# A change to a kernel

A Trainium2 kernel in raw Bass. Each change is traced through the code before it is run; then its result is given, and at the end why.

## The inputs

From the reference program:

~~~python
kernel_name = 'mk_adaln_d2_jaxref_r8_7bc368'
~~~

The reference program's inputs, by name, type and shape:

~~~text
L0_attn_hidden_states: float32 [1, 2048, 128]
L0_attn_q_w: float32 [1024, 128]
L0_attn_k_w: float32 [256, 128]
L0_attn_v_w: float32 [256, 128]
L0_attn_o_w: float32 [128, 1024]
L0_attn_dw_r: float32 [128, 1, 7]
L0_attn_pw_r: float32 [128, 128]
L0_attn_dw_i: float32 [128, 1, 7]
L0_attn_pw_i: float32 [128, 128]
L0_attn_gate_w: float32 [128, 128]
L0_attn_alpha_raw: float32 [1]
L0_ffn_w1_w: float32 [512, 128]
L0_ffn_w1_s: float32 [512]
L0_ffn_w2_w: float32 [512, 128]
L0_ffn_w2_s: float32 [512]
L0_ffn_h1_w: float32 [512, 512]
L0_ffn_h1_s: float32 [512]
L0_ffn_h2_w: float32 [512, 512]
L0_ffn_h2_s: float32 [512]
L0_ffn_w3_w: float32 [128, 512]
L0_ffn_w3_s: float32 [128]
L0_c: float32 [1, 128]
L0_wmod: float32 [128, 768]
L1_attn_qkv_w: float32 [384, 128]
L1_attn_qkv_b: float32 [384]
L1_attn_fc_w: float32 [128, 128]
L1_attn_fc_b: float32 [128]
L1_ffn_rw1: float32 [128, 512]
L1_ffn_rb1: float32 [512]
L1_ffn_rw2: float32 [512, 8]
L1_ffn_rb2: float32 [8]
L1_ffn_W1: float32 [8, 128, 512]
L1_ffn_b1: float32 [8, 512]
L1_ffn_W2: float32 [8, 512, 128]
L1_ffn_b2: float32 [8, 128]
L1_c: float32 [1, 128]
L1_wmod: float32 [128, 768]
~~~

## The kernel

This version passes the check below. Parts that the changes do not touch are left out, as marked.

~~~python
from collections import namedtuple
from contextlib import ExitStack
import numpy as np
import concourse.bass as bass
from concourse import mybir
F32 = mybir.dt.float32
F32R = mybir.dt.float32r
BF16 = mybir.dt.bfloat16
ALU = mybir.AluOpType
ACT = mybir.ActivationFunctionType
AX = mybir.AxisListType.X
P = 128
TOK = 2048
NT = TOK // P
TB = TOK // 512
C = 64
NCH = TOK // C
M = C // 2 + 1
KL = 4
NH_ = M - KL
KS = 7
HEADS, KV, HD = 16, 4, 64
FF = 512
FB = FF // P
H1, D1 = 16, 8
G4 = 4
HG = H1 // G4
# ... lines 28 to 34 stand in the diff
SPECTRAL = [("qw", 1024), ("kw", 256), ("vw", 256), ("ow", 1024), ("dw_r", KS), ("dw_i", KS), ("pw_r", 128),
            ("pw_i", 128), ("gate_w", 128), ("alpha", 1)]
FFN = [("w1", 512), ("w2", 512), ("h1", 2048), ("h2", 2048), ("w3", 512), ("s1", 4), ("s2", 4), ("hs1", 4),
       ("hs2", 4), ("s3", 1)]
ATTN = [("kw1", 512), ("qw1", 512), ("vw1", H1 * VW), ("vb1", H1 * VW), ("kb1", HG), ("qb1", HG), ("fc", 128),
        ("fcb", 1)]
MOE = [("rw1", 512), ("rb1", 4), ("rw2", 32), ("rb2", 8), ("ew1", EXP * FF), ("eb1", EXP * FB),
       ("ew2", EXP * FF), ("eb2", 128)]
def width(pack):
    return sum(n for _, n in pack)
SEMS = """x_in consts_in mods_in spectral_in ffn_in attn_in moe_in silu_sig silu_ready mod_ready vec stats ln_var ln_std
ln_z zT_ready hT_ready hT_first hT_second w_first w_second w2_split e_first e_second af_ready ah_ready bh_ready bf_ready hb_free diag_ready bcast_ready bcast_copied dft_ready spec_copied dc_ready qkv_ready q_copied
# ... lines 47 to 54 stand in the diff
    with ExitStack() as ctx:
        def sb(name, shape, dt=F32, where=ctx):
            return where.enter_context(nc.sbuf_tensor(name, shape, dt))
        sem = namedtuple("Semaphores", SEMS)(*[ctx.enter_context(nc.semaphore(n)) for n in SEMS])
        ps = ctx.enter_context(nc.psum_tensor("ps", [P, 8, 512], F32))
        x = sb("x", [P, NT, P])
        z = sb("z", [P, NT, P])
        hT = sb("hT", [P, TOK])
        CW = sb("CW", [P, width(CONSTS)])
        AW = sb("AW", [P, width(ATTN)])
        MW = sb("MW", [P, width(MOE)])
        st = sb("st", [P, NT, 6])
        mv = sb("mv", [P, NT, 2])
        ve = sb("ve", [P, NT])
        sd = sb("sd", [P, NT])
        rstd = sb("rstd", [P, NT])
        silu = sb("silu", [P, 2])
        modv = sb("modv", [P, 12])
        gsgn = sb("gsgn", [P, 4])
# ... lines 74 to 86 left out
        kb_lo = sb("kb_lo", [P, HG])
        qb_lo = sb("qb_lo", [P, HG])
        kb_one = sb("kb_one", [P, HG])
        fcbg = sb("fcbg", [P, 1])
        l0 = ExitStack()
        with l0:
            FW = sb("FW", [P, width(FFN)], where=l0)
            spectral = ExitStack()
            with spectral:
# ... lines 96 to 108 left out
                Pn = sb("Pn", [P, 2, G4, P], where=spectral)
                PT = sb("PT", [P, 2, 512], where=spectral)
                smax = sb("smax", [P, 2, G4], where=spectral)
                ssum = sb("ssum", [P, 2, G4], where=spectral)
                srcp = sb("srcp", [P, 2, G4], where=spectral)
                OT = sb("OT", [P, 8, 2, P], where=spectral)
                lowt = sb("lowt", [P, 2, NCH, KL], where=spectral)
            hT0 = [sb(f"hT0_{i}", [P, TOK], F32R, where=l0) for i in range(2)]
            w1_ = [sb(f"w1_{i}", [P, 2, FF], F32R, where=l0) for i in range(2)]
            h1_ = [sb(f"h1_{i}", [P, FB * FF], F32R, where=l0) for i in range(2)]
            h2_ = [sb(f"h2_{i}", [P, FB * FF], F32R, where=l0) for i in range(2)]
            tanh_t = sb("tanh_t", [P, 2, 512], where=l0)
            ug = sb("ug", [P, 2, 512], where=l0)
            af = sb("af", [P, 2, 512], where=l0)
            bf = sb("bf", [P, 2, 512], where=l0)
            act_a = [sb(f"act_a{i}", [P, FB, 512], F32R, where=l0) for i in range(2)]
            act_b = [sb(f"act_b{i}", [P, FB, 512], F32R, where=l0) for i in range(2)]
            act_c = sb("act_c", [P, FB, 512], where=l0)
            w3t = sb("w3t", [P, 4, P], where=l0)
        l1 = ExitStack()
        with l1:
            Ks = sb("Ks", [P, HG, TOK], F32R, where=l1)
            Qs = sb("Qs", [P, HG, TOK], F32R, where=l1)
# ... lines 132 to 138 stand in the diff
            mhi = sb("mhi", [P, 16], F32R, where=l1)
            mT = sb("mT", [8, 512], F32R, where=l1)
            U = sb("U", [P, 512], where=l1)
            rden = sb("rden", [P, 4, G4], where=l1)
        l2 = ExitStack()
        with l2:
            hT1 = [sb(f"hT1_{i}", [P, TOK], F32R, where=l2) for i in range(2)]
            rw1_ = [sb(f"rw1_{i}", [P, FF], F32R, where=l2) for i in range(2)]
            ew1_ = [sb(f"ew1_{i}", [P, EXP * FF], F32R, where=l2) for i in range(2)]
            OnT = sb("OnT", [P, 2, 512], where=l2)
            yT = sb("yT", [P, 2, 512], where=l2)
            rh = sb("rh", [P, FB, 512], where=l2)
            eh = sb("eh", [P, 2, FB, 512], where=l2)
            scT = sb("scT", [8, 512], where=l2)
            sc = sb("sc", [P, 4, 8], where=l2)
            cmp = sb("cmp", [P, 4, 8, 8], where=l2)
            tie = sb("tie", [P, 4, 8, 8], where=l2)
            rank = sb("rank", [P, 4, 8], where=l2)
# ... lines 157 to 161 left out
        def columns(tensor, pack):
            at, views = 0, {}
            for name, n in pack:
                views[name] = tensor[:, at:at + n]
                at += n
            return views
        cw, dw_, sw, fw, aw, mw = (columns(t, p) for t, p in ((CW, CONSTS), (DW, MODS), (SW, SPECTRAL), (FW, FFN),
                                                              (AW, ATTN), (MW, MOE)))
        ident = cw["ident"]
        def wide(ap, shape, axis):
            return ap.unsqueeze(axis).broadcast_to(shape)
        def bank(n):
            return ps[:, n, :]
        def tiles4(ap):
            return ap.rearrange("p (t d) -> p t d", t=4)
        def cols(i, size):
            return slice(i * size, (i + 1) * size) if isinstance(i, int) else bass.ts(i, size)
        def due(count):
# ... lines 180 to 196 stand in the diff
        early = 5
        def between(slot):
            total = len(stacks) - early + NT // 2
            lo, hi_ = early + total * slot // 32, early + total * (slot + 1) // 32
            n = len(stacks)
            return range(min(lo, n), min(hi_, n)), range(max(lo, n) - n, max(hi_, n) - n)
        groups = [(ri, j) for ri in range(2) for j in range(KV)]
        low_bank = (0, 1, 4, 5)
        mod_cols = modv[:, :].rearrange("p (k three) -> p k three", three=3)
        shift, gate_raw = mod_cols[:, :, 0], mod_cols[:, :, 2]
        block_ = ctx.enter_context(nc.Block())
        @block_.sync
        def _(sp):
            x_tiles = x_in.rearrange("(t p) d -> p t d", p=P)
            for b in range(TB):
                sp.dma_start(x[:, 4 * b:4 * b + 4, :], x_tiles[:, 4 * b:4 * b + 4, :]).then_inc(sem.x_in, 16)
            sp.dma_start(CW[:, :], consts_in).then_inc(sem.consts_in, 16)
            sp.dma_start(FW[:, :], ffn_in).then_inc(sem.ffn_in, 16)
# ... lines 215 to 228 stand in the diff
            for b in range(TB):
                sp.wait_ge(sem.x3_ready, b + 1)
                sp.dma_start(out_tiles[:, 4 * b:4 * b + 4, :], x[:, 4 * b:4 * b + 4, :]).then_inc(sem.out_done, 16)
            sp.wait_ge(sem.out_done, 16 * TB)
        @block_.gpsimd
        def _(pool):
            pool.memset(xhi[:, :, :, 0:KS - 1], 0.0).then_inc(sem.pad_zero, 1)
            pool.memset(Kp[:, :, :, :], 0.0).then_inc(sem.kv_zero, 1)
            pool.wait_ge(sem.mods_in, 16)
            pool.tensor_copy(mrow[:, :], dw_["mask_row"][0:32, :]).then_inc(sem.mask_ready, 1)
            pool.tensor_copy(mcol[:, :], dw_["mask_col"][0:32, :]).then_inc(sem.mask_ready, 1)
            pool.wait_ge(sem.x1_ready, TB)
            pool.wait_ge(sem.ffn_in, 16)
            pool.tensor_copy(h2_[0][:, :], fw["h2"]).then_inc(sem.w2_split, 1)
            pool.wait_ge(sem.w2_split, 1)
            pool.tensor_tensor(h2_[1][:, :], fw["h2"], h2_[0][:, :].bitcast(F32), ALU.subtract) \
                .then_inc(sem.w2_split, 1)
            def fill(qb, hg):
                if not (isinstance(qb, int) and qb == 0):
                    pool.wait_ge(sem.st_ready, 64 * (4 * (qb - 1) + hg + 1))
                pool.tensor_copy(Qb[:, hg, :], Qs[:, hg, cols(qb, 512)]).then_inc(sem.q_filled, 1)
            for hg in range(1, HG):
                pool.wait_ge(sem.kq_done, stacks.index((1, hg, 0)) + 1)
                fill(0, hg)
            pool.wait_ge(sem.kq_done, len(stacks))
            with pool.Fori(1, TB) as qb:
                for hg in range(HG):
                    fill(qb, hg)
        @block_.scalar
        def _(act):
# ... lines 259 to 267 left out
            def ln_out(k):
                for b in range(TB):
                    act.wait_ge(sem.zT_ready, TB * (k - 1) + b + 1)
                    act.activation(hT[:, 512 * b:512 * b + 512], bank(1 + b), ACT.Identity,
                                   bias=modv[:, 3 * k:3 * k + 1], scale=cv[:, k:k + 1]).then_inc(sem.hT_ready, 1)
                    if k != 2:
                        first = (hT0 if k == 1 else hT1)[0]
                        act.activation(first[:, 512 * b:512 * b + 512], bank(1 + b), ACT.Identity,
                                       bias=modv[:, 3 * k:3 * k + 1], scale=cv[:, k:k + 1]) \
# ... lines 277 to 280 left out
            for u in range(8):
                act.wait_ge(sem.dft_ready, u + 1)
                sp_ = spectrum(u % 4)
                act.activation(xhi[:, :, 4 * u:4 * u + 4, KS - 1:], sp_[:, :, :, KL:M], ACT.Identity,
                               scale=cv[:, 0:1]).then_inc(sem.spec_copied, 1)
                act.activation(xlo[:, :, 4 * u:4 * u + 4, :], sp_[:, :, :, 0:KL], ACT.Identity,
                               scale=cv[:, 0:1]).then_inc(sem.spec_copied, 1)
# ... lines 288 to 293 left out
            for half in range(2):
                rows = slice(64 * half, 64 * half + 64)
                act.activation(Kp[rows, :, half::2, :],
                               ps[rows, 0, :].rearrange("p (j r n) -> p r j n", j=2, r=2), ACT.Copy) \
# ... lines 298 to 302 left out
            act.activation(g_sb[:, :], ps[:, 2, 0:NCH], ACT.Sigmoid, scale=1.0 / C).then_inc(sem.g_ready, 1)
            def low_exp(i):
                act.wait_ge(sem.s_sub, i + 1)
                act.activation(Pn[:, i % 2, :, :], Pn[:, i % 2, :, :], ACT.Exp, scale=float(HD) ** -0.5) \
                   .then_inc(sem.s_exp, 1)
            low_exp(0)
            for i, (ri, j) in enumerate(groups):
# ... lines 310 to 314 left out
                rows = slice(64 * (j % 2), 64 * (j % 2) + 64)
                act.activation(OT[rows, 4 * (j // 2):4 * (j // 2) + 4, ri, :],
                               ps[rows, 2 + i % 2, :].rearrange("p (b n) -> p b n", b=4), ACT.Copy) \
# ... lines 318 to 335 left out
            def ffn_gates(tb):
# ... lines 337 to 339 left out
                for fb in range(FB):
                    act.wait_ge(sem.u_ready, 4 * tb + fb + 1)
                    act.activation(tanh_t[:, fb % 2, :], bank(fb % 2), ACT.Tanh, scale=hs[:, fb:fb + 1]) \
# ... lines 343 to 346 left out
            def ffn_b(tb):
                for ob in range(FB):
                    act.wait_ge(sem.h_ready, 8 * tb + ob + 1)
                    act.activation(act_b[0][:, ob, :], bank(4 + ob % 2), ACT.Gelu, scale=fw["hs1"][:, ob:ob + 1]) \
                       .then_inc(sem.bh_ready, 1)
                    if due(4 * tb + ob - 1):
                        act.wait_ge(sem.b_ready, 4 * tb + ob - 1)
                    act.activation(bf[:, ob % 2, :], bank(4 + ob % 2), ACT.Gelu, scale=fw["hs1"][:, ob:ob + 1]) \
                       .then_inc(sem.hb_free, 1)
            def ffn_c(tb):
                for ob in range(FB):
                    act.wait_ge(sem.h_ready, 8 * tb + 4 + ob + 1)
                    act.activation(act_c[:, ob, :], bank(4 + ob % 2), ACT.Gelu, scale=fw["hs2"][:, ob:ob + 1]) \
# ... lines 360 to 363 left out
            ffn_c(0)
            with act.Fori(1, TB - 1) as tb:
                ffn_b(tb)
                ffn_gates(tb + 1)
                ffn_c(tb)
            ffn_b(TB - 1)
            ffn_c(TB - 1)
            ln_std(2)
            ln_out(2)
            act.wait_ge(sem.attn_in, 16)
            for n, (kq, hg, tb) in enumerate(stacks):
                act.wait_ge(sem.kq_ready, n + 1)
                if due(n - 1):
                    act.wait_ge(sem.kq_done, n - 1)
                act.activation(hi[:, n % 2, :], bank(4 + n % 4), ACT.Identity, bias=(kb_lo, qb_lo)[kq][:, hg:hg + 1],
                               scale=cw[("lo_k", "lo_q")[kq]]).then_inc(sem.kq_hi, 1)
                if n == early - 1:
                    act.wait_ge(sem.kq_done, early)
# ... lines 382 to 398 stand in the diff
            with act.Fori(0, TB - 1) as qb:
                for s in range(4, 68):
                    exps(qb, s)
# ... lines 402 to 408 stand in the diff
                act.activation(OnT[:, b % 2, :], bank(b % 2), ACT.Copy).then_inc(sem.oT_copied, 1)
            act.wait_ge(sem.moe_in, 16)
            act.activation(rw1_[0][:, :], mw["rw1"], ACT.Copy).then_inc(sem.e_first, 1)
            def split_experts(e):
                act.activation(ew1_[0][:, e * FF:e * FF + FF], mw["ew1"][:, e * FF:e * FF + FF], ACT.Copy) \
                   .then_inc(sem.e_first, 1)
            fc_in(0)
            for b in range(TB):
                if b + 1 < TB:
                    fc_in(b + 1)
                for e in range(2 * b, 2 * b + 2):
                    split_experts(e)
                act.wait_ge(sem.fc_ready, b + 1)
                if due(b - 1):
                    act.wait_ge(sem.yn_ready, b - 1)
                act.activation(yT[:, b % 2, :], bank(2 + b % 2), ACT.Identity, bias=fcbg[:, 0:1],
                               scale=gv[:, 2:3]).then_inc(sem.fc_copied, 1)
            ln_std(3)
            ln_out(3)
            def moe(tb):
# ... lines 429 to 443 left out
                act.activation(gate[:, :, :], sc[:, :, :], ACT.Exp).then_inc(sem.gate_ready, 1)
# ... lines 445 to 449 left out
            with act.Fori(1, TB) as tb:
                moe(tb)
        @block_.tensor
        def _(pe):
# ... lines 454 to 494 left out
            def low_scores(i):
                ri, j = groups[i]
                if due(i - 3):
                    pe.wait_ge(sem.s_sub, i - 3)
                pe.matmul(bank(low_bank[i % 4]), mrow[:, :], mcol[:, :], start=True, stop=False, skip_group_check=True)
                for b in range(G4):
                    last = pe.matmul(ps[:, low_bank[i % 4], b * P:b * P + P],
                                     QT[:, 4 * (j // 2) + b, ri * P:ri * P + P], Kp[:, ri, j, :],
                                     start=False, stop=(b == G4 - 1), skip_group_check=True)
# ... lines 504 to 507 left out
            for i, (ri, j) in enumerate(groups):
                pe.wait_ge(sem.p_ready, i + 1)
                if due(i - 1):
                    pe.wait_ge(sem.o_copied, i - 1)
                for b in range(G4):
                    last = pe.transpose(ps[:, 2 + i % 2, b * P:b * P + P], Pn[:, i % 2, b, :], ident)
# ... lines 514 to 517 left out
                row = 64 * (j % 2)
                pe.matmul(ps[row:row + 64, 2 + i % 2, :], Vl[:, ri, 64 * j:64 * j + 64], PT[:, i % 2, :],
# ... lines 520 to 525 left out
            for ri in range(2):
                pe.wait_ge(sem.gelu_ready, ri + 1)
                for half in range(2):
                    n = 2 * ri + half
                    pe.matmul(ps[:, 4 + n, 0:16 * NH_], sw[("pw_r", "pw_i")[ri]],
                              cacc[:, ri, 16 * half:16 * half + 16, :].rearrange("p c f -> p (c f)"),
                              start=True, stop=True).then_inc(sem.pw_ready, 1)
            pe.wait_ge(sem.y_ready, 6)
            for b in range(4):
                for i in range(4):
                    t = 4 * b + i
                    last = pe.transpose(ps[:, 1 + b, i * P:i * P + P],
                                        Y[:, 2 * t:2 * t + 2, :].rearrange("p c k -> p (c k)"), ident)
# ... lines 539 to 548 left out
            def z_transposes(k):
                for b in range(TB):
                    pe.wait_ge(sem.ln_z, 17 * k + 1 + 4 * (b + 1))
                    for i in range(4):
                        last = pe.transpose(ps[:, 1 + b, i * P:i * P + P], z[:, 4 * b + i, :], ident)
# ... lines 554 to 565 left out
            def ffn_up(tb):
                v = both(hT0, every, cols(tb, 512))
                for fb in range(FB):
                    if due(4 * tb + fb - 1):
# ... lines 570 to 573 left out
            def ffn_hidden(tb, half):
                src, w, ready = ((act_a, h1_, sem.a_ready), (act_b, h2_, sem.b_ready))[half]
                for ob in range(FB):
                    if due(8 * tb + 4 * half + ob - 1):
                        pe.wait_ge(sem.hb_free, 8 * tb + 4 * half + ob - 1)
# ... lines 579 to 585 left out
            def ffn_down(tb):
                pe.wait_ge(sem.hb_free, 8 * tb + 8)
                if due(tb):
                    pe.wait_ge(sem.w3_scaled, tb)
                for qt in range(4):
                    for fb in range(FB):
                        last = pe.matmul(ps[:, 6, qt * P:qt * P + P], act_c[:, fb, qt * P:qt * P + P],
# ... lines 593 to 602 left out
            with pe.Fori(1, TB - 1) as tb:
# ... lines 604 to 609 left out
            ffn_hidden(TB - 1, 1)
            ffn_down(TB - 1)
            z_transposes(2)
            pe.wait_ge(sem.attn_in, 16)
            def stack(n):
                kq, hg, tb = stacks[n]
                if due(n - 3):
                    pe.wait_ge(sem.kq_done, n - 3)
                pe.matmul(bank(4 + n % 4), aw[("kw1", "qw1")[kq]][:, hg * P:hg * P + P],
                          hT[:, tb * 512:tb * 512 + 512], start=True, stop=True).then_inc(sem.kq_ready, 1)
            def value_tiles(u):
                pe.wait_ge(sem.kq_done, min(len(stacks), len(stacks) - 3 + u))
                if due(u - 3):
                    pe.wait_ge(sem.v_copied, u - 3)
                for i in range(2):
                    t = 2 * u + i
                    last = pe.matmul(ps[:, 4 + u % 4, 256 * i:256 * i + 256], hT[:, t * P:t * P + P], aw["vw1"],
                                     start=True, stop=True)
# ... lines 628 to 665 stand in the diff
                    if due(4 * qb + s // 16):
                        pe.wait_ge(sem.u_copied, 4 * qb + s // 16)
                for g in range(G4):
# ... lines 669 to 706 stand in the diff
            for n in range(early):
                stack(n)
            pe.wait_ge(sem.kq_done, early)
            for k in range(16):
                for half in range(2):
                    nat(0, k, half)
                    some_stacks, some_values = between(2 * k + half)
                    for n in some_stacks:
                        stack(n)
                    for u in some_values:
                        value_tiles(u)
            pe.wait_ge(sem.v_copied, NT // 2)
            for k in range(16, LEAD):
                for pair in range(2):
# ... lines 721 to 727 stand in the diff
                for s in range(4, 68):
# ... lines 729 to 738 stand in the diff
            turn_heads(0)
            for b in range(TB):
                if b + 1 < TB:
                    if due(b):
                        pe.wait_ge(sem.oT_copied, b)
                    turn_heads(b + 1)
                pe.wait_ge(sem.oT_copied, b + 1)
                if due(b - 1):
                    pe.wait_ge(sem.fc_copied, b - 1)
                pe.matmul(bank(2 + b % 2), aw["fc"], OnT[:, b % 2, :], start=True, stop=False)
                pe.matmul(bank(2 + b % 2), ident, hT[:, 512 * b:512 * b + 512], start=False, stop=True) \
                  .then_inc(sem.fc_ready, 1)
                pe.wait_ge(sem.fc_copied, b + 1)
                if due(b - 1):
                    pe.wait_ge(sem.aux_ready, b - 1)
                for i in range(4):
                    last = pe.transpose(ps[:, 4 + b % 2, i * P:i * P + P], yT[:, b % 2, i * P:i * P + P], ident)
                last.then_inc(sem.yn_ready, 1)
# ... lines 757 to 760 left out
            def moe(tb):
                v = both(hT1, every, cols(tb, 512))
                for fb in range(FB):
                    if due(4 * tb + fb - 1):
# ... lines 765 to 767 left out
                if due(tb):
# ... lines 769 to 774 left out
                def up(e):
                    for fb in range(FB):
                        if due(32 * tb + 4 * e + fb - 1):
# ... lines 778 to 781 left out
                def down(e):
                    pe.wait_ge(sem.eh_copied, 32 * tb + 4 * e + 4)
                    if due(4 * (8 * tb + e - 1)):
                        pe.wait_ge(sem.acc_step, 4 * (8 * tb + e - 1))
                    for qt in range(4):
                        for fb in range(FB):
                            col = e * FF + fb * P
                            last = pe.matmul(ps[:, 2 + e % 2, qt * P:qt * P + P],
                                             eh[:, e % 2, fb, qt * P:qt * P + P], mw["ew2"][:, col:col + P],
# ... lines 791 to 794 left out
                for qt in range(4):
                    last = pe.matmul(ps[:, 6, qt * 8:qt * 8 + 8], scT[:, qt * P:qt * P + P], ident[0:8, 0:8],
# ... lines 797 to 801 left out
                for qt in range(4):
                    last = pe.transpose(ps[0:8, 6, qt * P:qt * P + P], gate[:, qt, :], ident)
# ... lines 804 to 806 left out
                for qt in range(4):
                    last = pe.matmul(ps[:, 7, qt * P:qt * P + P], gtT[:, qt * P:qt * P + P], mw["eb2"][0:8, :],
# ... lines 809 to 816 left out
            with pe.Fori(1, TB) as tb:
                moe(tb)
        @block_.vector
        def _(dve):
# ... lines 821 to 882 left out
            def four(ap):
                return wide(ap, [P, G4, P], 2)
            def low_top(i):
                p = i % 2
                s4 = bank(low_bank[i % 4]).rearrange("p (b n) -> p b n", b=G4)
                dve.wait_ge(sem.s_ready, i + 1)
                if due(i - 1):
                    dve.wait_ge(sem.pT_ready, i - 1)
                dve.tensor_reduce(smax[:, p, :], s4, AX, ALU.max).then_inc(sem.s_max, 1)
# ... lines 892 to 894 left out
            for i in range(len(groups)):
# ... lines 896 to 900 left out
                dve.tensor_reduce(ssum[:, p, :], Pn[:, p, :, :], AX, ALU.add).then_inc(sem.s_sum, 1)
# ... lines 902 to 933 left out
            dve.tensor_scalar(diag[:, 0, :], ident, w3g[:, 0:1], None, ALU.mult).then_inc(sem.vec, 1)
            dve.wait_ge(sem.vec, 13)
            dve.tensor_scalar(diag[:, 1, :], ident, gv[:, 3:4], None, ALU.mult).then_inc(sem.diag_ready, 1)
# ... lines 937 to 957 left out
            def second_parts(k):
                first, second = hT0 if k == 1 else hT1
                for b in range(TB):
                    block = slice(512 * b, 512 * b + 512)
                    dve.wait_ge(sem.hT_first, TB * (k // 2) + b + 1)
                    dve.tensor_tensor(second[:, block], hT[:, block], first[:, block].bitcast(F32),
# ... lines 964 to 972 left out
            def ffn_gates(tb):
# ... lines 974 to 977 left out
                for fb in range(FB):
# ... lines 979 to 983 left out
                    if due(n - 2):
# ... lines 985 to 996 left out
            def ffn_out(tb):
                dve.wait_ge(sem.w3_ready, tb + 1)
                if due(tb):
                    dve.wait_ge(sem.x2_ready, tb)
# ... lines 1001 to 1004 left out
                dve.tensor_tensor(xt, xt, w3t[:, :, :], ALU.add).then_inc(sem.x2_ready, 1)
# ... lines 1006 to 1008 left out
            with dve.Fori(1, TB - 1) as tb:
                ffn_b(tb)
                ffn_out(tb - 1)
                ffn_gates(tb + 1)
            ffn_b(TB - 1)
            ffn_out(TB - 2)
            dve.wait_ge(sem.x2_ready, TB - 1)
            for b in range(TB - 1):
                ln_stats(2, b)
            ffn_out(TB - 1)
            dve.wait_ge(sem.x2_ready, TB)
            ln_stats(2, TB - 1)
            ln(2)
            def stack(n):
                kq, hg, tb = stacks[n]
                dve.wait_ge(sem.kq_hi, n + 1)
                dve.scalar_tensor_tensor(out=(Ks, Qs)[kq][:, hg, tb * 512:tb * 512 + 512], in0=bank(4 + n % 4),
                                         scalar=(kb_one, aw["qb1"])[kq][:, hg:hg + 1], in1=hi[:, n % 2, :].bitcast(F32),
                                         op0=ALU.add, op1=ALU.subtract).then_inc(sem.kq_done, 1)
            def value_tiles(u):
# ... lines 1029 to 1043 stand in the diff
                dve.wait_ge(sem.m_step, at + 1)
                dve.tensor_scalar(mhi[:, :], mn[:, :], -1.0, None, ALU.mult).then_inc(sem.m_step, 1)
                dve.wait_ge(sem.m_step, at + 2)
                mn4 = mn[:, :].rearrange("p (q g) -> p q g", g=G4)
                dve.tensor_scalar(m2[:, :, 0:4], mn4, -1.0, None, ALU.mult).then_inc(sem.m_step, 1)
                dve.wait_ge(sem.m_step, at + 3)
                dve.scalar_tensor_tensor(out=m2[:, :, 4:8], in0=mn4, scalar=-1.0,
                                                   in1=mhi[:, :].bitcast(F32).rearrange("p (q g) -> p q g", g=G4),
# ... lines 1052 to 1102 stand in the diff
                for s in range(4, 68):
                    step(qb, s)
            for s in range(4, 64):
                step(TB - 1, s)
            normalise(TB - 1, 4)
            dve.wait_ge(sem.e_first, 1)
            dve.tensor_tensor(rw1_[1][:, :], mw["rw1"], rw1_[0][:, :].bitcast(F32), ALU.subtract) \
               .then_inc(sem.e_second, 1)
            for b in range(TB):
                dve.wait_ge(sem.yn_ready, b + 1)
                xt = x[:, 4 * b:4 * b + 4, :]
                dve.tensor_tensor(xt, tiles4(bank(4 + b % 2)), xt, ALU.add).then_inc(sem.aux_ready, 1)
                dve.wait_ge(sem.aux_ready, b + 1)
                ln_stats(3, b)
                for e in range(2 * b, 2 * b + 2):
                    at = slice(e * FF, e * FF + FF)
                    dve.wait_ge(sem.e_first, e + 2)
                    dve.tensor_tensor(ew1_[1][:, at], mw["ew1"][:, at], ew1_[0][:, at].bitcast(F32), ALU.subtract) \
                       .then_inc(sem.e_second, 1)
            ln(3)
            second_parts(3)
            def moe(tb):
# ... lines 1125 to 1139 left out
                dve.tensor_reduce(rank[:, :, :], cmp[:, :, :, :], AX, ALU.add).then_inc(sem.gt_step, 1)
                dve.wait_ge(sem.gt_step, 13 * tb + 6)
                dve.tensor_reduce(top[:, :], sc[:, :, :], AX, ALU.max).then_inc(sem.gt_step, 1)
# ... lines 1143 to 1150 left out
                dve.tensor_reduce(gs[:, :], gate[:, :, :], AX, ALU.add).then_inc(sem.gt_step, 1)
# ... lines 1152 to 1158 left out
                for e in range(EXP):
# ... lines 1160 to 1164 left out
                    for qt in range(4):
                        dve.scalar_tensor_tensor(out=acc[:, qt, :], in0=ps[:, 2 + e % 2, qt * P:qt * P + P],
                                                 scalar=gate[:, qt, e:e + 1], in1=acc[:, qt, :],
# ... lines 1168 to 1175 left out
            with dve.Fori(1, TB) as tb:
                moe(tb)
def _pack(pack, parts):
    cols = []
    for name, n in pack:
# ... lines 1181 to 1183 left out
        cols.append(full)
    return np.ascontiguousarray(np.concatenate(cols, 1))
def _constants():
# ... lines 1187 to 1196 left out
    row = np.arange(P) % 32 // D1
    return {
        "dft": dft, "idft": idft, "ident": np.eye(P), "ones": np.ones((P, P)),
        "mask_row": (token == blocks), "mask_col": np.tile(np.where(token > blocks, -1e30, 0.0), (1, 4)),
        "before": np.tile(np.tril(np.ones((EXP, EXP)), -1).reshape(1, -1), (P, 1)),
        "lo_q": (row == 1)[:, None], "lo_k": (row == 2)[:, None],
# ... lines 1203 to 1208 left out
def _stack(w):
    out = np.zeros((HG, G4, 32) + w.shape[2:], np.float32)
    for part in range(3):
        out[:, :, part * D1:(part + 1) * D1] = w.reshape((HG, G4) + w.shape[1:])
    return out.reshape((HG, P) + w.shape[2:])
def kernel(**inputs):
# ... lines 1215 to 1219 left out
    q = i["L0_attn_q_w"].reshape(2, 2, G4, HD, P).transpose(0, 2, 1, 3, 4).reshape(HEADS * HD, P)
    o = i["L0_attn_o_w"].reshape(P, 2, 2, G4, HD).transpose(1, 3, 2, 4, 0).reshape(HEADS * HD, P)
# ... lines 1222 to 1265 left out
~~~

## The check

Each version is built for the chip and then run in the instruction-level simulator with its race detector on. The run must end, and the outputs must be finite and agree with the reference within bounds. A version can fail by a data race, a semaphore race, a deadlock, NaN or inf, wrong values, a read of memory that it has not written, or a refusal by the build. The simulator fills memory that was never written with NaN and refuses most reads of bytes that still belong to an earlier tile.

## Change 1, to the kernel above

~~~diff
--- before.py
+++ after.py
@@ -28,7 +28,7 @@
 VW = 16
 EXP = 8
 SCALE1 = float(D1) ** -0.5
-LEAD = 20
+LEAD = 21
 CONSTS = [("ident", 128), ("before", 64), ("ones", 128), ("lo_q", 1), ("lo_k", 1), ("one_rows", 1)]
 MODS = [("c", 2), ("wmod0", 768), ("wmod1", 768), ("dft", 4 * M), ("idft", 128), ("mask_row", 128),
         ("mask_col", 512)]
@@ -47,8 +47,8 @@
 kv_copied kv_zero gate_ready g_ready alpha_ready pad_zero conv_step gelu_ready pw_ready pw_step y_ready
 mask_ready s_ready s_max s_sub s_exp s_sum s_rcp p_ready pT_ready pT_copied o_ready o_copied aT_ready low_step
 yT_ready yT_copied idft_ready x1_ready u_ready t_ready ug_ready a_ready h_ready b_ready w3_ready w3_scaled
-x2_ready kq_ready kq_hi kq_done v_ready v_copied q_filled nat_ready nat_max m_step mT_ready
-mT_copied first_filled mrow_in st_ready exp_done pv_ready u_copied uT_ready u_rcp o_norm oT_ready oT_copied fc_ready
+x2_ready kq_ready kq_hi kq_done v_ready v_copied q_filled bank_ready bank_read m_step
+first_filled mrow_in st_ready exp_done pv_ready u_copied u_zero u_rcp oT_ready oT_copied fc_ready
 fc_copied yn_ready x3_ready rh_ready rh_copied sc_ready sc_copied scT_ready gt_step gtT_ready gtT_copied
 b2_ready acc_step eh_ready eh_copied ey_ready acc_ready out_ready out_done aux_ready""".split()
 def adaln_pair(nc, x_in, consts_in, mods_in, spectral_in, ffn_in, attn_in, moe_in, out):
@@ -132,7 +132,7 @@
             Qb = sb("Qb", [P, HG, 512], F32R, where=l1)
             V = sb("V", [P, NT, H1 * VW], where=l1)
             hi = sb("hi", [P, 2, 512], F32R, where=l1)
-            probs = sb("probs", [P, 8, 512], where=l1)
+            probs = sb("probs", [P, 16, 512], where=l1)
             mx = sb("mx", [P, 2, 4, 4, G4], where=l1)
             mn = sb("mn", [P, 16], where=l1)
             m2 = sb("m2", [P, 4, 8], where=l1)
@@ -180,17 +180,32 @@
             return not isinstance(count, int) or count > 0
         def spectrum(b):
             return ps[:, b, 0:4 * 2 * M].rearrange("p (c r f) -> p r c f", r=2, f=M)
-        turn_kt, rows_kt = 2, 13
-        score_bank, order = [], [4, 5, 7]
-        for n in range(64):
-            lent = any(4 * kt + 3 <= n <= 4 * kt + 6 for kt in (turn_kt, rows_kt))
-            b = next(b for b in order if not (lent and b == 7))
-            order = [o for o in order if o != b] + [b]
-            score_bank.append(b)
+        score_bank = [(4, 5, 7)[n % 3] for n in range(255)] + [5]
+        turn_kt, rows_kt = 2, 12
+        turns = [("nat", k, pair) for k in range(17) for pair in range(2)] + [("rows", 0)] \
+            + [("nat", k, pair) for k in range(17, LEAD) for pair in range(2)]
+        for s in range(256):
+            if 0 < s <= 256 - LEAD:
+                turns.append(("nat", s - 1 + LEAD, 1))
+            if s < 256 - LEAD:
+                turns.append(("nat", s + LEAD, 0))
+            if s % 16 == turn_kt and s > 16:
+                turns.append(("turn", s // 16))
+            if s % 16 == rows_kt and s < 240:
+                turns.append(("rows", s // 16 + 1))
+        turns.append(("turn", 16))
+        turn_at = {t: i for i, t in enumerate(turns)}
+        A_BLOCK = 2 * 64 + 2 * HG
+        def score(n):
+            return bank(score_bank[n % 256])
         def items_since(n):
-            return next(d for d in range(1, 64) if score_bank[(n - d) % 64] == score_bank[n])
-        def last_in_bank_7(kt):
-            return max(n for n in range(4 * kt + 4) if score_bank[n] == 7)
+            return next(d for d in range(1, 256) if score_bank[(n - d) % 256] == score_bank[n % 256])
+        def turn(qb, what, i, *pair):
+            if isinstance(qb, int):
+                return turn_at[(what, (64 if pair else HG) * qb + i) + pair]
+            return A_BLOCK * (qb - 1) + turn_at[(what, (64 if pair else HG) + i) + pair]
+        def turn_bank(what, i, *pair):
+            return 2 * (turn_at[(what, i) + pair] % 2)
         stacks = [(0, 0, tb) for tb in range(TB)] + [(1, 0, 0)] + [(0, 1, tb) for tb in range(TB)] \
             + [(1, hg, 0) for hg in range(1, HG)] + [(0, hg, tb) for hg in range(2, HG) for tb in range(TB)] \
             + [(1, hg, tb) for hg in range(HG) for tb in range(1, TB)]
@@ -215,14 +230,13 @@
             sp.dma_start(AW[:, :], attn_in).then_inc(sem.attn_in, 16)
             sp.dma_start(MW[:, :], moe_in).then_inc(sem.moe_in, 16)
             def put_max(qb, hg):
-                sp.wait_ge(sem.mT_copied, 4 * qb + hg + 1)
+                sp.wait_ge(sem.bank_read, turn(qb, "rows", hg) + 1)
                 for part in range(2):
-                    for g in range(G4):
-                        row = 32 * g + 24 + part
-                        sp.dma_start(Qb[row:row + 1, hg, :].bitcast(F32),
-                                     mT[4 * part + g:4 * part + g + 1, :].bitcast(F32)) \
-                          .then_inc(sem.mrow_in, 16)
-            with sp.Fori(0, TB) as qb:
+                    sp.dma_start(Qb[24 + part:P:32, hg, :].bitcast(F32), mT[4 * part:4 * part + 4, :].bitcast(F32)) \
+                      .then_inc(sem.mrow_in, 16)
+            for hg in range(HG):
+                put_max(0, hg)
+            with sp.Fori(1, TB) as qb:
                 for hg in range(HG):
                     put_max(qb, hg)
             out_tiles = out.rearrange("(t p) d -> p t d", p=P)
@@ -382,17 +396,15 @@
                     act.activation(Qb[:, 0, :], Qs[:, 0, 0:512].bitcast(F32), ACT.Copy).then_inc(sem.first_filled, 1)
             def exps(qb, s):
                 for g in range(G4):
-                    if s % 16 == 0 and g == 2 and not (isinstance(qb, int) and qb == 0 and s < 16):
-                        grp = 4 * qb + s // 16
-                        act.wait_ge(sem.pv_ready, 16 * grp)
-                        act.wait_ge(sem.o_norm, grp)
+                    if s % 16 == 1 and g == 2 and not (isinstance(qb, int) and qb == 0 and s < 16):
+                        act.wait_ge(sem.pv_ready, 16 * (4 * qb + s // 16))
                         act.activation(U[:, :], bank(6), ACT.Copy).then_inc(sem.u_copied, 1)
-                    n = 256 * qb + 4 * s + g
+                    n = 4 * s + g
                     if g == 0:
-                        if due(64 * qb + s - 1):
-                            act.wait_ge(sem.pv_ready, 64 * qb + s - 1)
-                    act.wait_ge(sem.st_ready, n + 1)
-                    act.activation(probs[:, 4 * (s % 2) + g, :], bank(score_bank[4 * (s % 16) + g]), ACT.Exp, scale=SCALE1) \
+                        if due(64 * qb + s - 3):
+                            act.wait_ge(sem.pv_ready, 64 * qb + s - 3)
+                    act.wait_ge(sem.st_ready, 256 * qb + n + 1)
+                    act.activation(probs[:, 4 * (s % 4) + g, :], score(n), ACT.Exp, scale=SCALE1) \
                        .then_inc(sem.exp_done, 1)
             for s in range(4):
                 exps(0, s)
@@ -402,7 +414,6 @@
             for s in range(4, 64):
                 exps(TB - 1, s)
             act.wait_ge(sem.pv_ready, 256)
-            act.wait_ge(sem.o_norm, 16)
             act.activation(U[:, :], bank(6), ACT.Copy).then_inc(sem.u_copied, 1)
             def fc_in(b):
                 act.wait_ge(sem.oT_ready, b + 1)
@@ -628,38 +639,31 @@
                 last.then_inc(sem.v_ready, 1)
             def nat(qb, k, pair):
                 hg, qt, c = k // 16 % 4, k % 16 // 4, k % 4
-                item = 64 * qb + k
                 if pair == 0 and k % 16 == 0:
                     if isinstance(qb, int) and qb == 0 and k == 0:
                         pe.wait_ge(sem.first_filled, 1)
                     else:
                         pe.wait_ge(sem.q_filled, 4 * qb + k // 16)
-                if due(2 * item + pair - 1):
-                    pe.wait_ge(sem.nat_max, 2 * item + pair - 1)
+                at = turn(qb, "nat", k, pair)
+                if due(at - 1):
+                    pe.wait_ge(sem.bank_read, at - 1)
                 for g in (2 * pair, 2 * pair + 1):
                     rows = slice(32 * g, 32 * g + 32)
-                    last = pe.matmul(bank(g), Qb[rows, hg, qt * P:qt * P + P], Ks[rows, hg, c * 512:c * 512 + 512],
-                                     start=True, stop=True)
-                last.then_inc(sem.nat_ready, 1)
+                    last = pe.matmul(bank(turn_bank("nat", k, pair) + g % 2), Qb[rows, hg, qt * P:qt * P + P],
+                                     Ks[rows, hg, c * 512:c * 512 + 512], start=True, stop=True)
+                last.then_inc(sem.bank_ready, 1)
             def max_rows(qb, grp):
                 pe.wait_ge(sem.m_step, 4 * (4 * qb + grp + 1))
-                if due(4 * qb + grp):
-                    pe.wait_ge(sem.o_norm, 4 * qb + grp)
-                    pe.wait_ge(sem.exp_done, 256 * qb + 64 * (grp - 1) + last_in_bank_7(rows_kt) + 1)
+                pe.wait_ge(sem.bank_read, turn(qb, "rows", grp) - 1)
                 for qt in range(4):
-                    last = pe.transpose(ps[0:8, 7, qt * P:qt * P + P], m2[:, qt, :], ident)
-                last.then_inc(sem.mT_ready, 1)
+                    last = pe.transpose(ps[0:8, turn_bank("rows", grp), qt * P:qt * P + P], m2[:, qt, :], ident)
+                last.then_inc(sem.bank_ready, 1)
             def turn_outputs(qb, grp):
                 pe.wait_ge(sem.u_copied, 4 * qb + grp)
-                pe.wait_ge(sem.o_norm, 4 * qb + grp)
-                pe.wait_ge(sem.mT_copied, 4 * qb + grp + 1 if not (isinstance(qb, int) and 4 * qb + grp == 16) else 16)
-                if isinstance(qb, int) and 4 * qb + grp == 16:
-                    pe.wait_ge(sem.exp_done, 1024)
-                else:
-                    pe.wait_ge(sem.exp_done, 256 * qb + 64 * grp + last_in_bank_7(turn_kt) + 1)
+                pe.wait_ge(sem.bank_read, turn(qb, "turn", grp) - 1)
                 for qt in range(4):
-                    last = pe.transpose(ps[:, 7, qt * P:qt * P + P], U[:, qt * P:qt * P + P], ident)
-                last.then_inc(sem.uT_ready, 1)
+                    last = pe.transpose(ps[:, turn_bank("turn", grp), qt * P:qt * P + P], U[:, qt * P:qt * P + P], ident)
+                last.then_inc(sem.bank_ready, 1)
             def values(qb, s):
                 hg, kt = s // 16 % 4, s % 16
                 if kt == 0:
@@ -669,38 +673,32 @@
                     pe.wait_ge(sem.exp_done, 256 * qb + 4 * s + g + 1)
                     col = (4 * hg + g) * VW
                     last = pe.matmul(ps[32 * g:32 * g + VW, 6, :], V[:, kt, col:col + VW],
-                                     probs[:, 4 * (s % 2) + g, :], start=(kt == 0), stop=(kt == 15))
+                                     probs[:, 4 * (s % 4) + g, :], start=(kt == 0), stop=(kt == 15))
                 last.then_inc(sem.pv_ready, 1)
             def step(qb, s):
                 hg, kt = s // 16 % 4, s % 16
-                last_block = isinstance(qb, int) and qb == TB - 1
+                first_block, last_block = (isinstance(qb, int) and qb == b for b in (0, TB - 1))
                 if kt == 0:
-                    pe.wait_ge(sem.mrow_in, 128 * (4 * qb + s // 16 + 1))
-                first = isinstance(qb, int) and qb == 0 and s == 0
+                    pe.wait_ge(sem.mrow_in, 32 * (4 * qb + s // 16 + 1))
                 def scores(g):
-                    n = 4 * kt + g
-                    free = 256 * qb + 4 * s + g - items_since(n) + 1
+                    n = 4 * s + g
+                    free = 256 * qb + n - items_since(n) + 1
                     if due(free):
                         pe.wait_ge(sem.exp_done, free)
-                    if n > 4 * turn_kt + 6 and n == min(m for m in range(4 * turn_kt + 7, 64) if score_bank[m] == 7):
-                        pe.wait_ge(sem.o_norm, 4 * qb + s // 16 + 1)
-                    if n > 4 * rows_kt + 6 and n == min(m for m in range(4 * rows_kt + 7, 64) if score_bank[m] == 7) \
-                            and not (last_block and s // 16 == 3):
-                        pe.wait_ge(sem.mT_copied, 4 * qb + s // 16 + 2)
                     rows = slice(32 * g, 32 * g + 32)
-                    pe.matmul(bank(score_bank[n]), Ks[rows, hg, kt * P:kt * P + P], Qb[rows, hg, :],
+                    pe.matmul(score(n), Ks[rows, hg, kt * P:kt * P + P], Qb[rows, hg, :],
                               start=True, stop=True).then_inc(sem.st_ready, 1)
                 scores(0)
-                if not first and not (last_block and s - 1 + LEAD >= 64):
+                if not (first_block and s == 0) and not (last_block and s - 1 + LEAD >= 64):
                     nat(qb, s - 1 + LEAD, 1)
                 scores(1)
-                if not first:
-                    values(qb, s - 1)
+                if not (first_block and s < 2):
+                    values(qb, s - 2)
                 scores(2)
                 if not (last_block and s + LEAD >= 64):
                     nat(qb, s + LEAD, 0)
                 scores(3)
-                if kt == turn_kt and not (isinstance(qb, int) and qb == 0 and s < 16):
+                if kt == turn_kt and not (first_block and s < 16):
                     turn_outputs(qb, s // 16)
                 if kt == rows_kt and not (last_block and s // 16 == 3):
                     max_rows(qb, s // 16 + 1)
@@ -721,7 +719,7 @@
                     nat(0, k, pair)
                 if k == 16:
                     max_rows(0, 0)
-            pe.wait_ge(sem.o_norm, 1)
+            pe.wait_ge(sem.u_zero, 1)
             for s in range(4):
                 step(0, s)
             with pe.Fori(0, TB - 1) as qb:
@@ -729,10 +727,11 @@
                     step(qb, s)
             for s in range(4, 64):
                 step(TB - 1, s)
+            values(TB - 1, 62)
             values(TB - 1, 63)
             turn_outputs(TB - 1, 4)
             def turn_heads(b):
-                pe.wait_ge(sem.o_norm, 17)
+                pe.wait_ge(sem.bank_read, len(turns))
                 for i in range(4):
                     last = pe.transpose(ps[:, b % 2, i * P:i * P + P], z[:, 4 * b + i, :], ident)
                 last.then_inc(sem.oT_ready, 1)
@@ -1029,15 +1028,14 @@
                 dve.wait_ge(sem.v_ready, u + 1)
                 dve.tensor_tensor(V[:, 2 * u:2 * u + 2, :], bank(4 + u % 4).rearrange("p (t n) -> p t n", t=2),
                                   wide(aw["vb1"], [P, 2, H1 * VW], 1), ALU.add).then_inc(sem.v_copied, 1)
-            def maxima(qb, k, pairs=(0, 1)):
-                for pair in pairs:
-                    dve.wait_ge(sem.nat_ready, 2 * (64 * qb + k) + pair + 1)
-                    dve.tensor_reduce(mx[:, k // 16 % 2, k % 16 // 4, k % 4, 2 * pair:2 * pair + 2],
-                                      ps[:, 2 * pair:2 * pair + 2, :], AX, ALU.max) \
-                       .then_inc(sem.nat_max, 1)
+            def maxima(qb, k, pair):
+                at = turn_bank("nat", k, pair)
+                dve.wait_ge(sem.bank_ready, turn(qb, "nat", k, pair) + 1)
+                dve.tensor_reduce(mx[:, k // 16 % 2, k % 16 // 4, k % 4, 2 * pair:2 * pair + 2], ps[:, at:at + 2, :],
+                                  AX, ALU.max).then_inc(sem.bank_read, 1)
             def minus_max(qb, grp):
                 at = 4 * (4 * qb + grp)
-                dve.wait_ge(sem.nat_max, 32 * (4 * qb + grp + 1))
+                dve.wait_ge(sem.bank_read, turn(qb, "nat", 16 * grp + 15, 1) + 1)
                 dve.tensor_reduce(mn[:, :].rearrange("p (q g) -> p q g", g=G4),
                                   mx[:, grp % 2, :, :, :].rearrange("p q c g -> p q g c"), AX, ALU.max) \
                    .then_inc(sem.m_step, 1)
@@ -1052,51 +1050,51 @@
                                                    op0=ALU.mult, op1=ALU.subtract).then_inc(sem.m_step, 1)
                 dve.wait_ge(sem.m_step, at + 4)
             def copy_max_rows(qb, grp):
-                dve.wait_ge(sem.mT_ready, 4 * qb + grp + 1)
-                if due(128 * (4 * qb + grp)):
-                    dve.wait_ge(sem.mrow_in, 128 * (4 * qb + grp))
-                dve.tensor_copy(mT[:, :], ps[0:8, 7, :]).then_inc(sem.mT_copied, 1)
+                dve.wait_ge(sem.bank_ready, turn(qb, "rows", grp) + 1)
+                if due(4 * qb + grp):
+                    dve.wait_ge(sem.mrow_in, 32 * (4 * qb + grp))
+                dve.tensor_copy(mT[:, :], ps[0:8, turn_bank("rows", grp), :]).then_inc(sem.bank_read, 1)
             def normalise(qb, grp):
-                done = 4 * qb + grp
-                dve.wait_ge(sem.uT_ready, done)
-                turned = bank(7).rearrange("p (q g w) -> p q g w", q=4, g=G4)
+                dve.wait_ge(sem.bank_ready, turn(qb, "turn", grp) + 1)
+                turned = bank(turn_bank("turn", grp)).rearrange("p (q g w) -> p q g w", q=4, g=G4)
                 dve.reciprocal(rden[:, :, :], turned[:, :, :, D1]).then_inc(sem.u_rcp, 1)
-                dve.wait_ge(sem.u_rcp, done)
+                dve.wait_ge(sem.u_rcp, 4 * qb + grp)
                 hg = (grp - 1) % 4
                 to = z[:, cols(qb, 4), hg * 32:hg * 32 + 32].rearrange("p q (g w) -> p q g w", w=D1)
                 dve.tensor_tensor(to, turned[:, :, :, 0:D1], wide(rden[:, :, :], [P, 4, G4, D1], 3), ALU.mult) \
-                   .then_inc(sem.o_norm, 1)
+                   .then_inc(sem.bank_read, 1)
             def step(qb, s):
                 kt, grp = s % 16, s // 16
-                last_block = isinstance(qb, int) and qb == TB - 1
-                ahead = not (last_block and s + LEAD >= 64)
-                if ahead:
-                    maxima(qb, s + LEAD, (0,))
-                if kt == turn_kt and not (isinstance(qb, int) and qb == 0 and s < 16):
+                first_block, last_block = (isinstance(qb, int) and qb == b for b in (0, TB - 1))
+                if not (first_block and s == 0) and not (last_block and s - 1 + LEAD >= 64):
+                    maxima(qb, s - 1 + LEAD, 1)
+                    if (s - 1 + LEAD) % 16 == 15:
+                        minus_max(qb, (s - 1 + LEAD) // 16)
+                if not (last_block and s + LEAD >= 64):
+                    maxima(qb, s + LEAD, 0)
+                if kt == turn_kt and not (first_block and s < 16):
                     normalise(qb, grp)
                 if kt == rows_kt and not (last_block and grp == 3):
                     copy_max_rows(qb, grp + 1)
-                if ahead:
-                    maxima(qb, s + LEAD, (1,))
-                if kt == rows_kt - 2 and not (last_block and grp == 3):
-                    minus_max(qb, grp + 1)
             for n in range(early):
                 stack(n)
             for k in range(16):
                 for half in range(2):
-                    maxima(0, k, (half,))
+                    maxima(0, k, half)
                     some_stacks, some_values = between(2 * k + half)
                     for n in some_stacks:
                         stack(n)
                     for u in some_values:
                         value_tiles(u)
             minus_max(0, 0)
-            maxima(0, 16)
+            for pair in range(2):
+                maxima(0, 16, pair)
             copy_max_rows(0, 0)
             dve.wait_ge(sem.v_copied, NT // 2)
-            dve.memset(bank(6), 0.0).then_inc(sem.o_norm, 1)
+            dve.memset(bank(6), 0.0).then_inc(sem.u_zero, 1)
             for k in range(17, LEAD):
-                maxima(0, k)
+                for pair in range(2):
+                    maxima(0, k, pair)
             for s in range(4):
                 step(0, s)
             with dve.Fori(0, TB - 1) as qb:
~~~

### Trace

1. Hunks in order.
 - Constants: `LEAD` 20 to 21.
 - Semaphores: `nat_ready/nat_max/mT_ready/mT_copied/uT_ready/o_norm` give way to `bank_ready`, `bank_read`, `u_zero`.
 - SBUF: `probs` 8 to 16 slots.
 - Tables: `score_bank` now 256 entries on banks 4, 5, 7; new `turns`, `turn()`, `turn_bank()` for bank pairs 0-1 and 2-3; `rows_kt` 12.
 - sync: two strided DMAs per `put_max`; `mrow_in` grows by 32.
 - scalar: `U` copied at kt 1; probs slot `s % 4`; `o_norm` waits gone.
 - tensor: nat, rows and turn items share two bank pairs; `values` lags by two steps; extra `values(TB - 1, 62)`.
 - vector: matching order; `minus_max` moves; `u_zero`.

2. Space. The `l1` tensors sum to 65536 (Ks, Qs) + 8192 + 16384 + 4096 + 32768 (probs) + 512 + 64 + 128 + 64 + 2048 + 2048 + 64 = 131904 bytes. `l0` after `spectral` closes holds FW 22596 + hT0 16384 + w1_ 8192 + h1_ and h2_ 32768 + tanh_t, ug, af, bf 16384 + act_a and act_b 32768 + act_c 8192 + w3t 2048 = 139332. That set fits already above the same outer tensors, so `l1` fits.

3. Does the shift of `mx`, `mT`, `U` put them on live `l0` bytes? If the scopes stack from one base, they now lie over the end of `act_b` and over `act_c`. DVE reaches `maxima` after `ffn_out(TB - 1)`, whose `dve.wait_ge(sem.w3_ready, tb + 1)` follows the PE reads; ACT writes `U` much later. Closed.

4. Turn indices. Prefix: nat 0..16 gives 0..33, rows 0 is 34, nat 17..20 gives 35..42. Step 0 adds nat(21,0) = 43; step 1 adds nat(21,1) = 44 and nat(22,0) = 45. Each 64 steps add 128 nat, 4 turns (kt 2) and 4 rows (kt 12) = 136 = `A_BLOCK`. The total is 512 + 16 + 16 = 544, which `len(turns)` makes `turn_heads` wait for.

5. Is the register form equal to the table? In the loop, nat uses k from 24 (pair 1, s = 4) to 88 (s = 67), keys 88..152; nat(88,1) is at step 68 and nat(24,1) at step 4, 136 apart. Turn 1 is at s = 18 and turn 5 at s = 82; rows 1 at 12 and rows 5 at 76. All match. At qb = 0, `A_BLOCK * (qb - 1)` is negative before the constant is added, but the sum is positive, whether folded or wrapped in a register. How the builder lowers it is not printed.

6. Local parity in `turn_bank`: 136 is even, so local k serves every block. The exception is turn 16, outside the period. Turn 4 lies at step 66: 44 + 130 + 3 + 4 = 181, then nat, nat, turn = 183, odd, bank 2. Turn 16 is 543, odd, bank 2 as well. Closed.

7. Do PE and DVE use the same order? PE step: nat(s-1+21,1), nat(s+21,0), turn, rows. DVE step: maxima 1, maxima 0, normalise, copy. The prefix has nat 16 both pairs, then rows 0, on both. PE waits `bank_read >= at - 1`, so item at-2, the last in that pair, has been read. In the last block, nat pair 1 ends at local s = 43 (global 235, k = 255) and rows 15 is at 236. All agree with `turns`.

8. Row tiles: nat pair g, g+1 goes to two banks, `g % 2`, so the Trainium skill's PSUM warning about different row tiles in one bank is met; reuse is behind `bank_read`. The `start=True` groups of a nat pair do not share a bank.

9. `score_bank` wraps: 252→4, 253→5, 254→7, 255→5, 256→4, 257→5. `items_since` gives 2 for 255, 4 for 256, 2 for 257, 4 for 258. n = 255 waits `exp_done >= 254`, item 253 finished. ACT can do 253 as soon as its score exists. At the start n = 0, 1, 2 give -3, 0, -1 and no wait, n = 3 waits 1. Closed.

10. `probs` slots: exps(s) waits `pv_ready >= s - 3`, meaning values(s-4) is done, the last reader of slot `s % 4`. PE issues values(s-4) in step s-2, so no cycle. Values run 0 and 1 at s = 2, 3; the loop ends at global 193, the last block starts at 194, and the tail gives 62 and 63. Total 256.

11. `U` copy: at s = 17, g = 2 ACT waits `pv_ready >= 16`. PE does values(15) in step 17 after scores(1), and needs only exps of step 15. values(16) in step 18 waits `u_copied` 1, and so does turn 1. Copies: 12 + 3 + 1 = 16, which turn 16 waits for. The copies at s = 65 belong to group 4 of the block.

12. Without `o_norm`, can ACT overwrite `U` at s = 33 while transposes of step 18 read it? It waits `pv_ready >= 32`, raised by values(31) after them on PE; the Trainium skill's TensorE page says MATMULs complete in program order, and transposes are MATMULs. The final copy waits 256, after turn 15. Closed.

13. `minus_max` runs when `(s + 20) % 16 == 15`, s = 11, 27, 43, 59: k = 31 gives group 1. PE rows at s = 12 wait `m_step >= 8`. All sixteen nat pairs-of-items of the group are read by then through `turn(qb, "nat", 16 * grp + 15, 1) + 1`. `m2` is rewritten only after DVE itself saw the previous rows transpose through `bank_ready`. `mx` alternates by group parity, with four groups per block.

14. DMA: `Qb[24 + part:P:32]` names partitions 24, 56, 88, 120 (or 25..121), four rows against `mT[4 * part:4 * part + 4]`, the old mapping. The partition step is in dim 0 and every later dim stays inside the row. Two DMAs give 32. The Trainium skill's DMA page warns about shared semaphores in flight: the next pair starts only after `copy_max_rows`, which waits `mrow_in >= 32 * (4qb + grp)`, so no count is met by a later pair. Nat reads of those Qb rows precede rows' `bank_read`. PE consumes at kt 0, four steps later.

15. Qb refill: nat k = 64 at s = 43 wants `q_filled >= 4qb + 4`; the fill waits scores through step 15. No cycle.

16. Tail: `turn_heads` writes banks 0, 1 after 544; fc uses banks 2, 3, where turn 16 has been read. Banks 4 and 5 are free since values(63) waits `exp_done` 1024. `u_zero` covers the bank 6 memset ahead of step 0. `normalise` waits `u_rcp` 1..16 and increments `bank_read` only after its second read.

17. No fault was found. The riskiest access is the unguarded rewrite of `U`, closed by `act.wait_ge(sem.pv_ready, 16 * (4 * qb + s // 16))`; next are the local bank parities, closed by the even `A_BLOCK` and by 183 and 543 both being odd. The remaining doubt is the lowering of the negative intermediate and of the stepped partition slice. The forecast is a pass.

Verdict before the run: it passes the check (chance of passing: 87 in 100).

### Result

The version deadlocked.

~~~text
DeadlockException: Deadlock detected!
simulate(): machine quiescent with 21 timeline(s) still parked — deadlock:
  core 0 I-10183: parked on SemWait { wait: SyncWait { sync_type: semaphore, id: 96, ant_name: Some("barrier_Pool_Activation_PE_DVE_SP_gather"), wait_mode: sem_ge_imm, wait_value: Some(4), wait_reg: None }, receive_overhead_ns: 8 }
  core 0 I-2283: parked on SemWait { wait: SyncWait { sync_type: semaphore, id: 186, ant_name: Some("st_ready"), wait_mode: sem_ge_imm, wait_value: Some(961), wait_reg: None }, receive_overhead_ns: 8 }
  core 0 I-7079: parked on SemWait { wait: SyncWait { sync_type: semaphore, id: 185, ant_name: Some("mrow_in"), wait_mode: sem_ge_imm, wait_value: Some(512), wait_reg: None }, receive_overhead_ns: 12 }
  core 0 I-9822: parked on SemWait { wait: SyncWait { sync_type: semaphore, id: 181, ant_name: Some("bank_ready"), wait_mode: sem_ge_imm, wait_value: Some(543), wait_reg: None }, receive_overhead_ns: 7 }
[cut]
~~~

## Trying a fix

PE waits `mrow_in` 512 = 32 * 16, rows 15; ACT waits `st_ready` 961 and DVE `bank_ready` 543, turn 15. So DVE has read items 0..541. SP's wait is cut off the message. `put_max(qb, 3)` in `sp.Fori(1, TB)` computes, at qb 3, 136 * 2 + 272 = 544 and waits for 545. But with `LEAD = 21` nat ends at step 235, three items short by step 236: the table has rows 15 at 541. SP needs the table form for the last block, as PE and DVE have it. Same slip in parity: local turns 3 and 4 (149, 183) both take bank 2, so turn 16's wait for 542 leaves `normalise` of item 542 unguarded; it needs 543. Rows 15 shares bank 0 with item 540, but `m_step` 64 covers that.

~~~diff
--- before.py
+++ after.py
@@ -237,7 +237,9 @@
             for hg in range(HG):
                 put_max(0, hg)
-            with sp.Fori(1, TB) as qb:
+            with sp.Fori(1, TB - 1) as qb:
                 for hg in range(HG):
                     put_max(qb, hg)
+            for hg in range(HG):
+                put_max(TB - 1, hg)
             out_tiles = out.rearrange("(t p) d -> p t d", p=P)
             for b in range(TB):
@@ -730,4 +732,5 @@
             values(TB - 1, 62)
             values(TB - 1, 63)
+            pe.wait_ge(sem.bank_read, len(turns) - 1)
             turn_outputs(TB - 1, 4)
             def turn_heads(b):
~~~

SP now waits for `bank_read` 542 before rows 15, which DVE has already raised, so its two DMAs bring `mrow_in` to 512 and the scores resume. The added PE wait for 543 needs only turn 15, issued earlier, so it closes no cycle. No space or increment changes. What remains is a value or race fault in the last steps that the deadlock hid; the peeled loop repeats the register indices exactly for blocks 1 and 2. Chance of passing: 90 in 100.

The patched version passed the check.

The run confirms that `put_max(TB - 1, hg)` lets SP finish. The added wait was not tested alone, so no run shows the bank 2 race or that this line cured it; the patched version was not run on a chip. By the code the patch cures both faults. It gives up the overlap of turn 16's transposes with turn 15's `normalise`; mending `turn_bank` to use the real position at `TB - 1` would free the bank for it, though the order of turn 15's reads of `rden` before the next `reciprocal` would then rest on the vector queue alone.

## Why change 1 failed

The rule, from the code, is that a wait must not exceed the sum of its increments: 545 is asked of a semaphore that can reach only 544. Before the change, `put_max` waited for `mT_copied`, which grew by exactly four in every block, so a register `qb` was right in the last block too. The same counts would hang a chip.

The second rule is that PE may rewrite the quadrants of a bank that another engine has read only after a wait, or a barrier, that covers the last read of them. `turn(...) - 1` leaves out the item just before, which by itself is sound only while neighbours alternate between bank pairs; where they do not, another wait must cover the read, as `m_step` does for rows 15. Before the change, `turn_outputs` waited on `o_norm` for the previous `normalise`.

The trace in hindsight. Step 5 went wrong. "All match" did not extend the periodic form to the last trip of a register loop. Step 14 checked the DMAs' rows, sizes and `mrow_in` counts, but never computed the `bank_read` wait of `with sp.Fori(1, TB) as qb:`. Steps 4 and 7 already held the total of 544 and the real position 236 of rows 15, so evaluating it at `qb` 3 would have shown 545.

Step 6 is false too: turn 16 is not the only exception, since rows 15 (local 136, real 541) and turn 15 (local 149, real 542) change parity. Step 17 repeats this closure. Step 8's "reuse is behind `bank_read`" holds for the nat items but not for turn 16. Step 7's claim that item at-2 is the last in its bank pair fails for rows 15, turn 15 and turn 16; only turn 16 is left unguarded by it. The deadlock came first, so this race was never run. In the patched version PE's wait for `len(turns) - 1` orders turn 15's reads before turn 16's transposes, and through `bank_ready` also orders turn 15's reads of `rden` before the next `reciprocal`.

To carry over. When semaphore counts come from a periodic formula, evaluate it at the last trip of every engine's loop, including the DMA issuer's, and compare with the real list and the total increments. Check bank parity at the irregular tail in the same way.
